# A change to a kernel

A Trainium2 kernel in raw Bass. Each change is traced through the code before it is run; then its result is given, and at the end why.

## The inputs

From the reference program:

~~~python
kernel_name = 'mk_xattn_ffn_d1_seqx_r8_073fe8'
~~~

The reference program's inputs, by name, type and shape:

~~~text
x: float32 [8, 128, 256]
ctx_512: float32 [8, 128, 64]
L0_xattn_Wq: float32 [256, 256]
L0_xattn_Wkv_expand: float32 [512, 64]
L0_xattn_Wout: float32 [256, 256]
L0_ffn_gate_weight: float32 [8, 256]
L0_ffn_gate_lora_A: float32 [16, 256]
L0_ffn_gate_lora_B: float32 [8, 16]
L0_ffn_gate_up_proj: float32 [8, 256, 256]
L0_ffn_down_proj: float32 [8, 128, 256]
L0_ffn_gup_lora_A: float32 [8, 16, 256]
L0_ffn_gup_lora_B: float32 [8, 256, 16]
L0_ffn_down_lora_A: float32 [8, 16, 128]
L0_ffn_down_lora_B: float32 [8, 256, 16]
~~~

## The kernel

This version passes the check below. Parts that the changes do not touch are left out, as marked.

~~~python
import concourse.bass as bass
from concourse import mybir
from contextlib import ExitStack
F32 = mybir.dt.float32
F32R = mybir.dt.float32r
BF16 = mybir.dt.bfloat16
ALU = mybir.AluOpType
ACT = mybir.ActivationFunctionType
AX = mybir.AxisListType
def cross_attention_moe_kernel(nc, x, ctx_kv, Wq, Wkv, Wout, gate_w, gate_A, gate_B,
                               gate_up, down, gup_A, gup_B, down_A, down_B, out):
    P = 128
    B, S, H = x.shape
    L = ctx_kv.shape[2]
    HD = 16
    NH = H // HD
    E = gate_w.shape[0]
    R = gate_A.shape[0]
    I = down.shape[1]
    HC = H // P
    NT = B
    GT = 4
    NG = NT // GT
    GN = GT * P
    NC = NH // 4
    VW = HD + 1
    SLOTS_Q = (0, 0, 0, 1, 1, 2)
    SLOTS_K = (0, 1, 2, 0, 1, 0)
    NS = len(SLOTS_Q)
    KS = NS * HD
    KM = KS + 3
    SCALE = 0.25
    LORA = 2.0
    EPS = 1e-5
    MASKED = -2.0 ** 127
    ONE_ONE = 1.00193786621093750
    ORDER = (2, 3, 0, 1)
    ROUTER_AT = GT + 1
    HEAD_AT = lambda i: i % HC * (NH // HC) + i // HC
    NM = (HC + 1) * E // 2
    EARLY = 6
    MERGE_BANK = lambda n: (3, 3, 4, 6, 3, 4)[n] if n < EARLY else (4, 6)[n % 2]
    MERGE_STEPS = (NM - EARLY) // 2
    ctx = ExitStack()
    with ctx:
        def sb(name, shape, dt=F32):
            return ctx.enter_context(nc.sbuf_tensor(name, shape, dt))
        def sem(name):
            return ctx.enter_context(nc.semaphore(name))
# ... lines 50 to 80 left out
        dn_hi = sb("dn_hi", [P, E, H], F32R)
        probsT = sb("probsT", [P, 2, NH, P])
        q_st = sb("q_st", [KM, 3, NH, P], BF16)
        k_st = sb("k_st", [KM, 3, NH, P], BF16)
        v_sb = sb("v_sb", [P, NT, NH, VW])
        xT_hi = sb("xT_hi", [P, HC, NT * P], F32R)
        xT_lo = sb("xT_lo", [P, HC, NT * P], F32R)
# ... lines 88 to 94 left out
        minus_half = sb("minus_half", [P, NT])
        m_sb = sb("m_sb", [P, 2, NH])
        m_rest = sb("m_rest", [P, NH])
        m_parts = sb("m_parts", [P, 3, NH], BF16)
        mT = sb("mT", [3 * NH, P], BF16)
        oT_sb = sb("oT_sb", [P, 4, P])
        r_den = sb("r_den", [P, NH])
        o_nat = sb("o_nat", [P, NH, HD])
        oT_hi = sb("oT_hi", [P, HC, P], F32R)
        oT_lo = sb("oT_lo", [P, HC, P], F32R)
# ... lines 105 to 110 left out
        earlier = sb("earlier", [P, E, E])
# ... lines 112 to 120 left out
        w_parts = sb("w_parts", [P, GT, 3, E], BF16)
        wT = sb("wT", [3 * E, NG, GN], BF16)
        pick = sb("pick", [3 * E, E, P], BF16)
        dnA_bd = raw[:, :].rearrange("p (e n) -> p e n", e=E)
        with nc.sbuf_tensor("upA_bd", [P, E, H], F32) as upA_bd:
# ... lines 126 to 128 left out
        with ExitStack() as early:
            def sbe(name, shape, dt=F32):
                return early.enter_context(nc.sbuf_tensor(name, shape, dt))
# ... lines 132 to 137 left out
        qk_dram = nc.dram_tensor("qk_parts", (2, NT, 3, HD, NH // HC, HC, P), BF16, kind="Internal").ap()
        bank = [ctx.enter_context(nc.psum_tensor(f"bank{i}", [P, 512], F32)) for i in range(8)]
        X2_BANK = lambda t: (bank[7][:, HC * P:2 * HC * P] if t < NT - 1 else bank[5][:, 0:HC * P])\
            .rearrange("p (a n) -> p a n", a=HC)
        QK_BANK = lambda j: bank[(5, 6, 7, 2)[j]]
        QK_PART = lambda j, t: parts[:, j // HC, t, :, j % HC, :]
        def merge_slice(w_up, w_dn, n):
            if n < HC * E // 2:
                c, e0 = divmod(2 * n, E)
                return w_up[:, c, e0:e0 + 2, :]
            e0 = 2 * n - HC * E
            return w_dn[:, e0:e0 + 2, :]
# ... lines 150 to 154 left out
        def S_(name):
            if name not in made:
                made[name] = sem(name)
            return made[name]
# ... lines 159 to 166 left out
        def _(sp):
            for g in range(NG):
                if g == 0:
                    sp.dma_start(x_sb[:, 0:GT, :], x_v[:, 0:GT, :]).then_inc(ld["x0"], 16)
                    sp.dma_start(wkv_raw, wkv_v).then_inc(ld["wkv"], 16)
                    sp.dma_start(ctx_sb[:, :, :], ctx_v).then_inc(ld["ctx"], 16)
                    sp.dma_start(wq_raw, Wq.rearrange("(c p) h -> p c h", p=P)).then_inc(ld["wq"], 16)
                else:
                    sp.dma_start(x_sb[:, GT:NT, :], x_v[:, GT:NT, :]).then_inc(ld["x1"], 16)
            sp.dma_start(upA_raw[:, :], gup_A.rearrange("e r h -> (e r) h")).then_inc(ld["upA"], 16)
# ... lines 177 to 188 left out
            def write_parts(g, which):
                sp.wait_ge(S_("k_part3" if which else "q_part3"), HC * (g + 1))
                for t in range(3):
                    dst = qk_dram[which, g * GT:(g + 1) * GT, t].rearrange("t d h c n -> (d h) t (c n)")
                    sp.dma_start(dst, parts[:, which, t, :, :, :].rearrange("p t c n -> p t (c n)"))\
                        .then_inc(S_("k_written" if which else "q_written"), 16)
            def load_stack(b):
                if b >= 3:
# ... lines 197 to 203 left out
                for part, (first, count) in enumerate(((0, 3), (3, 2), (5, 1))):
                    src = qk_dram[0, b, part].rearrange("d h c n -> d (h c n)")[None].to_broadcast([count, HD, NH * P])
                    dst = q_st[first * HD:(first + count) * HD, b % 3, :, :].rearrange("p h n -> p (h n)")
                    sp.dma_start(dst, src).then_inc(stack_loaded[b % 3], 16)
            def load_max(b):
                sp.wait_ge(S_("mT_copied"), b + 1)
                sp.dma_start(q_st[KS:KM, b % 3, :, :], mT[:, :]).then_inc(m_loaded[b % 2], 16)
            write_parts(0, 1)
            write_parts(0, 0)
# ... lines 213 to 217 left out
            for b in range(NT):
                if b + 1 < NT:
                    load_max(b + 1)
                if b + 3 < NT:
                    load_stack(b + 3)
            for g in range(NG):
                for k in range(2):
                    sp.wait_ge(S_("out_ready"), 2 * g + k + 1)
                    t0 = g * GT + 2 * k
                    sp.dma_start(out_v[:, t0:t0 + 2, :], x_sb[:, t0:t0 + 2, :]).then_inc(S_("stored"), 16)
            sp.wait_ge(S_("stored"), 16 * 2 * NG)
        @block.gpsimd
        def _(pool):
            step = [0]
            def link(ins):
                step[0] += 1
                ins.then_inc(S_("pool_chain"), 1)
                pool.wait_ge(S_("pool_chain"), step[0])
# ... lines 236 to 240 left out
            def k_third_parts(g):
                for i in range(HC):
                    pool.wait_ge(S_("part2"), 4 * g + i + 1)
                    pool.tensor_tensor(QK_PART(ORDER[i], 2), rest[:, i, :].rearrange("p (t n) -> p t n", t=GT),
                                       QK_PART(ORDER[i], 1), ALU.subtract).then_inc(S_("k_part3"), 1)
            def normaliser(which, lo, hi, name, n):
                pool.wait_ge(S_(name), n)
                link(pool.tensor_scalar(var_eps[:, lo:hi], mv[:, which, lo:hi, 1], EPS, None, ALU.add))
                pool.tensor_tensor(rstd[:, which, lo:hi], var_eps[:, lo:hi], minus_half[:, lo:hi], ALU.pow)\
                    .then_inc(S_("rstd1_ready" if which == 0 else "rstd2_ready"), 1)
            pool.wait_ge(S_("ident_made"), 1)
            pool.memset(k_st[KS:KM, :, :, :].bitcast(F32), ONE_ONE).then_inc(S_("k_ones"), 1)
# ... lines 253 to 282 left out
            def merge_low(n):
                if n == 0:
                    pool.wait_ge(S_("k_written"), 16 * 3 * NG)
                    pool.wait_ge(S_("q_written"), 16 * 3 * NG)
                    pool.wait_ge(S_("k_part3"), 2 * NG)
                    pool.wait_ge(S_("q_part3"), 2 * NG)
                    pool.wait_ge(S_("v_proj"), 2 * NG)
                    pool.wait_ge(S_("q_proj"), 2 * NG)
                pool.wait_ge(S_("highs_ready"), n + 1)
                pool.tensor_tensor(merge_slice(up_lo, dn_lo, n), merge_slice(up_w, dn_w, n),
                                   merge_slice(up_hi, dn_hi, n).bitcast(F32), ALU.subtract).then_inc(S_("lows_ready"), 1)
# ... lines 294 to 306 left out
        def _(act):
            def high(out_, in_, done, scale=1.0):
                act.activation(out_, in_, ACT.Copy, scale=scale).then_inc(S_(done), 1)
            def first_part(g, i):
                j = ORDER[i]
                act.wait_ge(S_("q_proj" if j < HC else "k_proj"), HC * g + j % HC + 1)
                if g:
                    act.wait_ge(S_("q_written" if j < HC else "k_written"), 16 * 3 * g)
                high(QK_PART(j, 0), QK_BANK(j)[:, :].rearrange("p (t n) -> p t n", t=GT), "part1")
            def second_part(g, i):
                act.wait_ge(S_("rest_ready"), 4 * g + i + 1)
                high(QK_PART(ORDER[i], 1), rest[:, i, :].rearrange("p (t n) -> p t n", t=GT), "part2")
            act.wait_ge(S_("wkv_T"), 1)
# ... lines 320 to 323 left out
            for ic in range(HC):
                high(wqT_hi[:, ic, :].rearrange("p (a d h) -> p a h d", a=HC, d=HD),
                     bank[2][:, ic * H:(ic + 1) * H].rearrange("p (a h d) -> p a h d", a=HC, d=HD), "wq_hi_ready", SCALE)
            for g in range(NG):
                act.wait_ge(S_("c_T"), g + 1)
                if g:
# ... lines 330 to 332 left out
                for ic in range(HC):
                    act.wait_ge(S_("x_T"), HC * g + ic + 1)
                    high(xT_hi[:, ic, xT_src(g)], bank[ic][:, :], "xT_hi_ready")
                first_part(g, 0)
                first_part(g, 1)
                for k in range(2):
                    act.wait_ge(S_("v_proj"), 2 * g + k + 1)
                    t0 = g * GT + 2 * k
                    high(v_sb[:, t0:t0 + 2, :, 0:HD],
                         bank[3 + k][:, :].rearrange("p (t h d) -> p t h d", t=2, d=HD), "v_ready")
                second_part(g, 0)
                second_part(g, 1)
                if g == 1:
                    act.wait_ge(S_("wo_T"), 1)
                    high(woT_hi[:, :, :].rearrange("p a n -> p (a n)"), bank[0][:, :], "wo_hi_ready")
                    act.wait_ge(S_("wr_T"), 1)
                    act.wait_ge(S_("wr_zero"), 2)
                    high(wr_hi[:, :, 0:E], bank[1][:, 0:HC * E].rearrange("p (a e) -> p a e", a=HC), "wr_hi_ready")
                first_part(g, 2)
                first_part(g, 3)
                second_part(g, 2)
                second_part(g, 3)
                if g == 0:
                    act.wait_ge(S_("gb_T"), 1)
                    high(gbT[:, :], bank[3][0:R, 0:E], "gbT_ready", LORA)
            def merge_high(n):
                act.wait_ge(S_("merged"), n + 1)
                high(merge_slice(up_hi, dn_hi, n), merge_slice(up_w, dn_w, n), "highs_ready")
            def copy_logits(g, bk):
                act.wait_ge(S_("lgT_ready"), g + 1)
                high(lgT[:, :], bk[0:E, :], "lgT_copied")
            def exp_logits(g):
                act.wait_ge(S_("lsub_ready"), g + 1)
                act.activation(lexp[:, :, :], lsub[:, :, :], ACT.Exp).then_inc(S_("lexp_ready"), 1)
            def copy_weights(g, bk):
                act.wait_ge(S_("wT_ready"), g + 1)
                act.activation(wT[:, g, :], bk[0:3 * E, 0:GN // 2].bitcast(BF16), ACT.Copy).then_inc(S_("wT_copied"), 1)
            def mT_copy(b):
                act.wait_ge(S_("mT_ready"), b + 1)
                if b:
                    act.wait_ge(m_loaded[(b - 1) % 2], 16 * ((b - 1) // 2 + 1))
                act.activation(mT[:, :], bank[5][0:3 * NH, 0:P // 2].bitcast(BF16), ACT.Copy).then_inc(S_("mT_copied"), 1)
            def exp_chunk(b, c):
                act.wait_ge(S_("sT_ready"), NC * b + c + 1)
                if b >= 2 and c == 0:
                    act.wait_ge(S_("pv_done"), b - 1)
                act.activation(probsT[:, b % 2, 4 * c:4 * c + 4, :].rearrange("p h n -> p (h n)"),
                               bank[2 + c % 2][:, :], ACT.Exp).then_inc(S_("exp_done"), 1)
            def silu_step(n):
                act.wait_ge(S_("gate_ready"), n + 1)
                if n >= 2:
                    act.wait_ge(S_("gated_ready"), n - 1)
                act.activation(silu[:, n % 2, :], bank[n % 2][:, :], ACT.Silu).then_inc(S_("silu_ready"), 1)
            def x2T_high(t):
                act.wait_ge(S_("x2_T"), t + 1)
                high(xT_hi[:, :, t * P:(t + 1) * P], X2_BANK(t), "x2T_hi")
            for n in range(EARLY // 2):
                merge_high(n)
            mT_copy(0)
            for b in range(NT + 1):
                if b < NT:
                    exp_chunk(b, 0)
                    exp_chunk(b, 1)
                if b == 0:
                    for n in range(EARLY // 2, EARLY):
                        merge_high(n)
                if b == NT:
                    copy_weights(0, bank[4])
                if b >= 2:
                    x2T_high(b - 2)
                if b == NT:
                    silu_step(1)
                if b < NT:
                    exp_chunk(b, 2)
                    exp_chunk(b, 3)
                if 1 <= b <= NT:
                    act.wait_ge(S_("o_T"), b)
                    if b >= 2:
                        act.wait_ge(S_("o_out"), b - 1)
                    high(oT_hi[:, :, :].rearrange("p a n -> p (a n)"), bank[6][:, 0:HC * P], "oT_hi_ready")
                if b < MERGE_STEPS:
                    merge_high(EARLY + 2 * b)
                if b < NT:
                    if b + 1 < NT:
                        mT_copy(b + 1)
                    act.wait_ge(S_("pv_done"), b + 1)
                    if b:
                        act.wait_ge(S_("on_ready"), b)
                    high(oT_sb[:, :, :].rearrange("p a n -> p (a n)"), bank[4][:, :], "oT_copied")
                if b < MERGE_STEPS:
                    merge_high(EARLY + 2 * b + 1)
                if b == NT - 1:
                    act.wait_ge(S_("lows_ready"), NM)
                    silu_step(0)
                if b == ROUTER_AT:
                    copy_logits(0, bank[6])
                if b == ROUTER_AT + 1:
                    exp_logits(0)
            for n in range(NG * E):
                k = n % 2
                act.wait_ge(S_("h_ready"), n + 1)
                if n >= 2:
                    act.wait_ge(S_("down_done"), n - 1)
                high(h_hi[:, k, :], h_f[:, k, :], "h_hi_ready")
                if n + 2 < NG * E:
                    silu_step(n + 2)
                if n == 0:
                    x2T_high(NT - 1)
                if n == 2:
                    copy_logits(1, bank[5])
                if n == 3:
                    exp_logits(1)
                if n == 5:
                    copy_weights(1, bank[5])
        @block.vector
        def _(dve):
            step = [0]
            def link(ins):
                step[0] += 1
                ins.then_inc(S_("dve_chain"), 1)
                dve.wait_ge(S_("dve_chain"), step[0])
            def low(out_, in_, hi, done, scale=1.0):
                dve.scalar_tensor_tensor(out=out_, in0=in_, scalar=scale, in1=hi.bitcast(F32), op0=ALU.mult,
                                         op1=ALU.subtract).then_inc(S_(done), 1)
            def norm_stats(which, t, done, src=None):
                link(dve.bn_stats(stats[:, which, t, :], x_sb[:, t, :]))
                dve.bn_aggr(mv[:, which, t, :], stats[:, which, t, :]).then_inc(S_(done), 1)
            def normalise(which, t, out_, done):
                dve.tensor_scalar(out_, x_sb[:, t, :], mv[:, which, t, 0:1], rstd[:, which, t:t + 1],
                                  ALU.subtract, ALU.mult).then_inc(S_(done), 1)
            def normalise_group(g):
                dve.wait_ge(S_("rstd1_ready"), g + 1)
                if g:
                    dve.wait_ge(S_("x_T"), HC * g)
                for t in range(GT):
                    normalise(0, g * GT + t, xhat[:, t, :], "xhat_ready")
# ... lines 469 to 471 left out
            def group_stats(g):
                dve.wait_ge(ld[f"x{g}"], 16)
                for t in range(g * GT, (g + 1) * GT):
                    norm_stats(0, t, "mv1_ready")
            def input_lows(g):
                dve.wait_ge(S_("cT_hi"), g + 1)
                low(cT[L:P, :], bank[4][L:P, :], cT[L:P, :], "cT_lo")
                for ic in range(HC):
                    dve.wait_ge(S_("xT_hi_ready"), HC * g + ic + 1)
                    low(xT_lo[:, ic, xT_src(g)], bank[ic][:, :], xT_hi[:, ic, xT_src(g)], "xT_lo_ready")
            def remainder(g, i):
                j = ORDER[i]
                dve.wait_ge(S_("part1"), 4 * g + i + 1)
                if g:
                    if i < HC:
                        dve.wait_ge(S_("k_part3"), HC * (g - 1) + i + 1)
                    else:
                        dve.wait_ge(S_("q_part3"), HC * (g - 1) + i - HC + 1)
                dve.tensor_tensor(rest[:, i, :].rearrange("p (t n) -> p t n", t=GT),
                                  QK_BANK(j)[:, :].rearrange("p (t n) -> p t n", t=GT), QK_PART(j, 0), ALU.subtract)\
                    .then_inc(S_("rest_ready"), 1)
            def q_third_part(g, i):
                dve.wait_ge(S_("part2"), 4 * g + i + 1)
                dve.tensor_tensor(QK_PART(ORDER[i], 2), rest[:, i, :].rearrange("p (t n) -> p t n", t=GT),
                                  QK_PART(ORDER[i], 1), ALU.subtract).then_inc(S_("q_part3"), 1)
            def merge(n):
                if n == 0:
                    dve.wait_ge(ld["up"], 32)
                if n == HC * E // 2:
                    dve.wait_ge(ld["dn"], 16)
                dve.wait_ge(S_("lora_product"), n + 1)
                w = merge_slice(up_w, dn_w, n)
                dve.tensor_tensor(w, bank[MERGE_BANK(n)][:, :].rearrange("p (e n) -> p e n", e=2), w, ALU.add)\
                    .then_inc(S_("merged"), 1)
            group_stats(0)
            dve.wait_ge(S_("wkv_hi_ready"), 2)
# ... lines 508 to 543 left out
            remainder(1, 3)
            for n in range(1, EARLY // 2):
                merge(n)
            def max_chunk(b, c):
                dve.wait_ge(S_("s_ready"), NC * b + c + 1)
                dve.reduce_max(m_sb[:, b % 2, 4 * c:4 * c + 4], bank[c % 2][:, :].rearrange("p (h n) -> p h n", h=4), AX.X)\
                    .then_inc(S_("max_done"), 1)
            def max_parts(b):
                m = m_sb[:, b % 2, :]
                dve.wait_ge(S_("max_done"), NC * (b + 1))
                if b:
                    dve.wait_ge(S_("mT_ready"), b)
                link(dve.tensor_scalar(m_parts[:, 0, :], m, -1.0, None, ALU.mult))
                link(dve.scalar_tensor_tensor(out=m_rest[:, :], in0=m, scalar=-1.0, in1=m_parts[:, 0, :],
                                              op0=ALU.mult, op1=ALU.subtract))
                link(dve.tensor_copy(m_parts[:, 1, :], m_rest[:, :]))
                dve.tensor_tensor(m_parts[:, 2, :], m_rest[:, :], m_parts[:, 1, :], ALU.subtract)\
                    .then_inc(S_("m_parts_ready"), 1)
            def route_logits(g):
                dve.wait_ge(S_("lg_ready"), g + 1)
                link(dve.tensor_copy(lg[:, :, :], bank[5][:, 0:GT * E].rearrange("p (t e) -> p t e", e=E)))
                link(dve.reduce_max(lmax[:, :], lg[:, :, :], AX.X))
                dve.tensor_tensor(lsub[:, :, :], lg[:, :, :], lmax[:, :, None].to_broadcast([P, GT, E]), ALU.subtract)\
                    .then_inc(S_("lsub_ready"), 1)
            def route_choose(g):
                other = lg[:, :, None, :].to_broadcast([P, GT, E, E])
                mine = lg[:, :, :, None].to_broadcast([P, GT, E, E])
                link(dve.tensor_tensor(above[:, :, :, :], other, mine, ALU.is_gt))
                link(dve.tensor_tensor(equal[:, :, :, :], other, mine, ALU.is_equal))
                link(dve.tensor_tensor(equal[:, :, :, :], equal[:, :, :, :],
                                       earlier[:, None, :, :].to_broadcast([P, GT, E, E]), ALU.mult))
                link(dve.tensor_tensor(above[:, :, :, :], above[:, :, :, :], equal[:, :, :, :], ALU.add))
                link(dve.reduce_sum(rank[:, :, :], above[:, :, :, :], AX.X))
                link(dve.tensor_scalar(chosen[:, :, :], rank[:, :, :], 1.5, None, ALU.is_lt))
            def route_weights(g):
                dve.wait_ge(S_("lexp_ready"), g + 1)
                link(dve.tensor_tensor(lpick[:, :, :], lexp[:, :, :], chosen[:, :, :], ALU.mult))
                link(dve.reduce_sum(lsum[:, :], lpick[:, :, :], AX.X))
                link(dve.reciprocal(linv[:, :], lsum[:, :]))
                link(dve.tensor_tensor(wts[:, :, :], lpick[:, :, :], linv[:, :, None].to_broadcast([P, GT, E]), ALU.mult))
                link(dve.tensor_copy(w_parts[:, :, 0, :], wts[:, :, :]))
                link(dve.tensor_tensor(w_rest[:, :, :], wts[:, :, :], w_parts[:, :, 0, :], ALU.subtract))
                link(dve.tensor_copy(w_parts[:, :, 1, :], w_rest[:, :, :]))
                dve.tensor_tensor(w_parts[:, :, 2, :], w_rest[:, :, :], w_parts[:, :, 1, :], ALU.subtract)\
                    .then_inc(S_("w_parts_ready"), 1)
            def add_residual(g):
                dve.wait_ge(S_("down_done"), (g + 1) * E)
                for k in range(2):
                    t0 = g * GT + 2 * k
                    dve.tensor_tensor(x_sb[:, t0:t0 + 2, :], bank[6 + k][:, :].rearrange("p (t n) -> p t n", t=2),
                                      x_sb[:, t0:t0 + 2, :], ALU.add).then_inc(S_("out_ready"), 1)
            def gate(n):
                k = n % 2
                if n == 0:
                    dve.wait_ge(S_("lows_ready"), NM)
                dve.wait_ge(S_("silu_ready"), n + 1)
                dve.wait_ge(S_("up_ready"), n + 1)
                dve.tensor_tensor(gated[:, k, :], bank[2 + k][:, :], silu[:, k, :], ALU.mult).then_inc(S_("gated_ready"), 1)
            def weigh(n):
                k = n % 2
                dve.wait_ge(S_("gated_ready"), n + 1)
                dve.wait_ge(S_("weight_ready"), n + 1)
                dve.tensor_tensor(h_f[:, k, :], bank[4][:, :], gated[:, k, :], ALU.mult).then_inc(S_("h_ready"), 1)
            for c in range(NC):
                max_chunk(0, c)
            max_parts(0)
            max_chunk(1, 0)
            max_chunk(1, 1)
            max_chunk(1, 2)
            q_third_part(1, 2)
            q_third_part(1, 3)
            for n in range(EARLY // 2, EARLY):
                merge(n)
            dve.wait_ge(S_("router_consts"), 1)
            def x2_normalise(t):
                dve.wait_ge(S_("rstd2_ready"), t + 1)
                if t:
                    dve.wait_ge(S_("x2_T"), t)
                normalise(1, t, x2hat[:, :], "x2hat_ready")
            def x2T_low(t):
                dve.wait_ge(S_("x2T_hi"), t + 1)
                low(xT_lo[:, :, t * P:(t + 1) * P], X2_BANK(t), xT_hi[:, :, t * P:(t + 1) * P], "x2T_lo")
            for b in range(NT + 1):
                if b + 1 < NT:
                    max_chunk(b + 1, 3)
                    max_parts(b + 1)
                if b >= 2:
                    x2_normalise(b - 2)
                if b == NT:
                    gate(0)
                if 1 <= b <= NT:
                    dve.wait_ge(S_("on_ready"), b)
                    on = bank[5][:, :].rearrange("p (h w) -> p h w", h=NH)
                    link(dve.reciprocal(r_den[:, :], on[:, :, HD]))
                    dve.tensor_tensor(o_nat[:, :, :], on[:, :, 0:HD], r_den[:, :, None].to_broadcast([P, NH, HD]), ALU.mult)\
                        .then_inc(S_("o_nat_ready"), 1)
                if b + 2 < NT:
                    max_chunk(b + 2, 0)
                if b < MERGE_STEPS:
                    merge(EARLY + 2 * b)
                if b >= 2:
                    x2T_low(b - 2)
                if 1 <= b <= NT:
                    dve.wait_ge(S_("oT_hi_ready"), b)
                    low(oT_lo[:, :, :].rearrange("p a n -> p (a n)"), bank[6][:, 0:HC * P],
                        oT_hi[:, :, :].rearrange("p a n -> p (a n)"), "oT_lo_ready")
                if b + 2 < NT:
                    max_chunk(b + 2, 1)
                if 1 <= b <= NT:
                    t = b - 1
                    if b == ROUTER_AT + 2:
                        route_choose(0)
                    if b == NT:
                        weigh(0)
                    dve.wait_ge(S_("o_out"), b)
                    link(dve.tensor_tensor(x_sb[:, t, :], bank[7][:, 0:H], x_sb[:, t, :], ALU.add))
                    norm_stats(1, t, "mv2_ready")
                if b < MERGE_STEPS:
                    merge(EARLY + 2 * b + 1)
                if b + 2 < NT:
                    max_chunk(b + 2, 2)
                if b == ROUTER_AT + 1:
                    route_logits(0)
                if b == ROUTER_AT + 2:
                    route_weights(0)
            for n in range(NG * E):
                g, e = divmod(n, E)
                k = n % 2
                if n:
                    weigh(n)
                if n + 1 < NG * E:
                    gate(n + 1)
                if n == 1:
                    x2T_low(NT - 1)
                if n == E:
                    add_residual(0)
                dve.wait_ge(S_("h_hi_ready"), n + 1)
                dve.tensor_tensor(h_lo[:, k, :], h_f[:, k, :], h_hi[:, k, :].bitcast(F32), ALU.subtract)\
                    .then_inc(S_("h_lo_ready"), 1)
                if n == 0:
                    x2_normalise(NT - 1)
                if n == 3:
                    route_logits(1)
                    route_choose(1)
                if n == 4:
                    route_weights(1)
            add_residual(1)
        @block.tensor
        def _(pe):
            def products(out_, pairs, done=None, start=True, stop=True, **kw):
                for i, (a, m) in enumerate(pairs):
                    last = pe.matmul(out_, a, m, start=start and i == 0, stop=stop and i == len(pairs) - 1, **kw)
                if done:
                    last.then_inc(S_(done), 1)
            def transpose_twice(out_, in_):
                pe.transpose(out_[0:L, :], in_, ident[:, :])
                return pe.matmul(out_[L:P, :], in_, ident[:, :], start=True, stop=True)
# ... lines 701 to 705 left out
            def context_T(g):
                if g == 0:
                    pe.wait_ge(ld["ctx"], 16)
                else:
                    pe.wait_ge(S_("v_ready"), 2 * g)
                for t in range(GT):
                    last = transpose_twice(bank[4][:, t * P:(t + 1) * P], ctx_sb[:, g * GT + t, :])
                last.then_inc(S_("c_T"), 1)
            def x_T(g):
                pe.wait_ge(S_("xhat_ready"), GT * (g + 1))
                if g:
                    pe.wait_ge(S_("xT_lo_ready"), HC * g)
                for ic in range(HC):
                    for t in range(GT):
                        last = pe.transpose(bank[ic][:, t * P:(t + 1) * P], xhat[:, t, ic * P:(ic + 1) * P], ident[:, :])
                    last.then_inc(S_("x_T"), 1)
            def kv_proj(g):
# ... lines 723 to 727 left out
                if g:
                    pe.wait_ge(S_("rest_ready"), 4 * g)
                    pe.wait_ge(S_("v_ready"), 2 * g)
                for oc in range(HC):
                    cols = slice(oc * P, (oc + 1) * P)
                    products(QK_BANK(HC + oc)[:, :], [(wkv_hi[:, cols], cT[:, :]), (wkv_lo[:, cols], cT[:, :])], "k_proj")
                if g:
                    pe.wait_ge(S_("merged"), 1)
                for k in range(2):
                    for t in range(2):
                        tok = slice((2 * k + t) * P, (2 * k + t + 1) * P)
                        products(bank[3 + k][:, t * H:(t + 1) * H],
                                 [(cT[:, tok], wkv_hi[:, H:2 * H]), (cT[:, tok], wkv_lo[:, H:2 * H])],
                                 "v_proj" if t else None)
            def q_proj(g):
                pe.wait_ge(S_("xT_lo_ready"), HC * (g + 1))
                for oc in range(HC):
                    cols = slice(oc * P, (oc + 1) * P)
                    products(QK_BANK(oc)[:, :],
                             [(w[:, ic, cols], xt[:, ic, xT_src(g)]) for ic in range(HC)
                              for w, xt in ((wqT_hi, xT_hi), (wqT_hi, xT_lo), (wqT_lo, xT_hi))], "q_proj")
            pe.wait_ge(ld["wq"], 16)
            for ic in range(HC):
                for oc in range(HC):
                    last = pe.transpose(bank[2][:, ic * H + oc * P:ic * H + (oc + 1) * P],
                                        wq_raw[:, oc, ic * P:(ic + 1) * P], ident[:, :])
            last.then_inc(S_("wq_T"), 1)
            context_T(0)
            x_T(0)
            kv_proj(0)
            q_proj(0)
            x_T(1)
            context_T(1)
            pe.wait_ge(ld["gate"], 48)
            pe.wait_ge(S_("v_ready"), 2)
            pe.transpose(bank[3][0:R, 0:E], gb_raw[:, :], ident[0:E, 0:E]).then_inc(S_("gb_T"), 1)
            pe.wait_ge(S_("gbT_ready"), 1)
            pe.wait_ge(ld["upB"], 32)
            pe.wait_ge(ld["dnB"], 32)
            for k, b_raw in enumerate((upB_raw, dnB_raw)):
                for c in range(HC):
                    last = pe.transpose(bank[3][:, k * H + c * P:k * H + (c + 1) * P],
                                        b_raw[:, c, :, :].rearrange("p e r -> p (e r)"), ident[:, :])
            last.then_inc(S_("lora_T"), 1)
            def lora_product(n):
                if n == 0:
                    pe.wait_ge(S_("lora_ready"), 1)
                    pe.wait_ge(S_("upA_spread"), 1)
                if n == 1:
                    pe.wait_ge(S_("v_ready"), 2 * NG)
                if n == 3:
                    pe.wait_ge(S_("rest_ready"), 4 * NG)
                if EARLY // 2 < n <= EARLY + 1:
                    pe.wait_ge(S_("merged"), (2, 3, 6, 4)[n - EARLY // 2 - 1])
                if n == HC * E // 2:
                    pe.wait_ge(S_("dnA_spread"), 1)
                for k in range(2):
                    out_ = bank[MERGE_BANK(n)][:, k * H:(k + 1) * H]
                    if n < HC * E // 2:
                        c, e0 = divmod(2 * n, E)
                        pair = (upA_bd[:, e0 + k, c * P:(c + 1) * P], loraBT[:, 0, :])
                    else:
                        pair = (dnA_bd[:, 2 * n - HC * E + k, :], loraBT[:, 1, :])
                    products(out_, [pair], "lora_product" if k else None)
            lora_product(0)
            kv_proj(1)
            pe.wait_ge(ld["wo"], 16)
            pe.wait_ge(S_("xT_lo_ready"), HC * NG)
            for ic in range(HC):
                for oc in range(HC):
                    last = pe.transpose(bank[0][:, ic * H + oc * P:ic * H + (oc + 1) * P],
                                        wo_raw[:, oc, ic * P:(ic + 1) * P], ident[:, :])
            last.then_inc(S_("wo_T"), 1)
            for ic in range(HC):
                products(bank[1][:, ic * E:(ic + 1) * E],
                         [(gw_raw[:, ic * P:(ic + 1) * P], ident[0:E, 0:E]), (ga_raw[:, ic * P:(ic + 1) * P], gbT[:, :])],
                         "wr_T" if ic else None)
            q_proj(1)
            for n in range(1, EARLY // 2):
                lora_product(n)
            def s_chunk(b, c):
                n = NC * b + c
                if c == 0:
                    pe.wait_ge(stack_loaded[b % 3], 16 * 6 * (b // 3 + 1))
                if b == 0 and c == 0:
                    pe.wait_ge(S_("wo_lo_ready"), 1)
                    pe.wait_ge(S_("wr_lo_ready"), 1)
                if n >= 2:
                    pe.wait_ge(S_("max_done"), n - 1)
                pe.matmul(bank[c % 2][:, :], ident_b[:, :], causal[:, :, :].rearrange("p h n -> p (h n)"),
                          start=True, stop=True, skip_group_check=True)
                for j in range(4):
                    h = 4 * c + j
                    last = pe.matmul(bank[c % 2][:, j * P:(j + 1) * P], q_st[0:KS, b % 3, h, :], k_st[0:KS, b % 3, h, :],
                                     start=False, stop=True, skip_group_check=True)
                last.then_inc(S_("s_ready"), 1)
            def sT_chunk(b, c):
                n = NC * b + c
                if c == 0:
                    pe.wait_ge(m_loaded[b % 2], 16 * (b // 2 + 1))
                if n == 1:
                    pe.wait_ge(S_("merged"), 5)
                if n >= 2:
                    pe.wait_ge(S_("exp_done"), n - 1)
                for j in range(4):
                    h = 4 * c + j
                    last = pe.matmul(bank[2 + c % 2][:, j * P:(j + 1) * P], k_st[0:KM, b % 3, h, :], q_st[0:KM, b % 3, h, :],
                                     start=True, stop=True)
                last.then_inc(S_("sT_ready"), 1)
            def max_T(b):
                if b == 0:
                    pe.wait_ge(S_("rest_ready"), 4 * NG)
                pe.wait_ge(S_("m_parts_ready"), b + 1)
                pe.transpose(bank[5][0:3 * NH, 0:P // 2].bitcast(BF16), m_parts[:, :, :].rearrange("p t h -> p (t h)"),
                             ident_b[:, :]).then_inc(S_("mT_ready"), 1)
            def lgT(g, bk):
                pe.wait_ge(S_("x2T_lo"), GT * (g + 1))
                products(bk[:, :], [(w[:, ic, :], xt[:, ic, xT_src(g)]) for ic in range(HC)
                                    for w, xt in ((wr_hi, xT_hi), (wr_hi, xT_lo), (wr_lo, xT_hi))], "lgT_ready")
            def lg_T(g):
                pe.wait_ge(S_("lgT_copied"), g + 1)
                for t in range(GT):
                    last = pe.transpose(bank[5][:, t * E:(t + 1) * E], lgT_rows[:, t * P:(t + 1) * P], ident[0:E, 0:E])
                last.then_inc(S_("lg_ready"), 1)
            def w_T(g, bk):
                pe.wait_ge(S_("w_parts_ready"), g + 1)
                for t in range(GT):
                    last = pe.transpose(bk[0:3 * E, t * P // 2:(t + 1) * P // 2].bitcast(BF16),
                                        w_parts[:, t, :, :].rearrange("p k e -> p (k e)"), ident_b[:, :])
                last.then_inc(S_("wT_ready"), 1)
            def gate_up_half(n, half, done):
                g, e = divmod(n, E)
                cols = slice(half * I, (half + 1) * I)
                products(bank[2 * half + n % 2][:, :],
                         [(w[:, ic, e, cols], xt[:, ic, xT_src(g)]) for ic in range(HC)
                          for w, xt in ((up_hi, xT_hi), (up_hi, xT_lo), (up_lo, xT_hi))], done)
            def gate_step(n):
                if n >= 2:
                    pe.wait_ge(S_("silu_ready"), n - 1)
                gate_up_half(n, 0, "gate_ready")
            def up_step(n):
                if n >= 2:
                    pe.wait_ge(S_("gated_ready"), n - 1)
                gate_up_half(n, 1, "up_ready")
            def weight_step(n):
                g, e = divmod(n, E)
                if e == 0:
                    pe.wait_ge(S_("wT_copied"), g + 1)
                if n:
                    pe.wait_ge(S_("h_ready"), n)
                products(bank[4][:, :], [(pick[:, e, :], wT[:, g, :])], "weight_ready")
            def down_step(n):
                g, e = divmod(n, E)
                k = n % 2
                pe.wait_ge(S_("h_lo_ready"), n + 1)
                if n == 0:
                    pe.wait_ge(S_("mv2_ready"), NT)
                    pe.wait_ge(S_("x2T_lo"), NT - 1)
                if e == 0 and g:
                    pe.wait_ge(S_("out_ready"), 2 * g)
                for t in range(GT):
                    tok = slice(t * P, (t + 1) * P)
                    for i, (a, w) in enumerate(((h_hi, dn_hi), (h_hi, dn_lo), (h_lo, dn_hi))):
                        last = pe.matmul(bank[6 + t // 2][:, (t % 2) * H:(t % 2 + 1) * H], a[:, k, tok], w[:, e, :],
                                         start=e == 0 and t % 2 == 0 and i == 0, stop=e == E - 1 and i == 2,
                                         skip_group_check=True)
                last.then_inc(S_("down_done"), 1)
            pe.wait_ge(S_("causal_made"), 1)
            pe.wait_ge(S_("k_ones"), 1)
            pe.wait_ge(S_("v_ones"), 1)
            for c in range(NC):
                s_chunk(0, c)
            s_chunk(1, 0)
            max_T(0)
            s_chunk(1, 1)
            s_chunk(1, 2)
            for n in range(EARLY // 2, EARLY):
                lora_product(n)
            def x2_T(t):
                pe.wait_ge(S_("x2hat_ready"), t + 1)
                for ic in range(HC):
                    last = pe.transpose(X2_BANK(t)[:, ic, :], x2hat[:, ic * P:(ic + 1) * P], ident[:, :])
                last.then_inc(S_("x2_T"), 1)
            for b in range(NT + 1):
                if b + 1 < NT:
                    s_chunk(b + 1, 3)
                if b == NT:
                    pe.wait_ge(S_("exp_done"), NC * NT)
                    up_step(0)
                    up_step(1)
                if b < NT:
                    sT_chunk(b, 0)
                if b < NT:
                    sT_chunk(b, 1)
                if 1 <= b <= NT:
                    pe.wait_ge(S_("oT_copied"), b)
                    if b < NT:
                        pe.wait_ge(S_("mT_copied"), b + 1)
                    if b == ROUTER_AT + 2:
                        pe.wait_ge(S_("lsub_ready"), 1)
                    for c in range(4):
                        last = pe.transpose(bank[5][:, c * P:(c + 1) * P], oT_sb[:, c, :], ident[:, :])
                    last.then_inc(S_("on_ready"), 1)
                if b + 2 < NT:
                    s_chunk(b + 2, 0)
                if b < MERGE_STEPS:
                    lora_product(EARLY + 2 * b)
                if b == NT:
                    w_T(0, bank[4])
                if b >= 2:
                    x2_T(b - 2)
                if b == NT:
                    weight_step(0)
                if b < NT:
                    sT_chunk(b, 2)
                    sT_chunk(b, 3)
                if 1 <= b <= NT:
                    pe.wait_ge(S_("o_nat_ready"), b)
                    if b == ROUTER_AT + 1:
                        pe.wait_ge(S_("lgT_copied"), 1)
                    if b <= MERGE_STEPS:
                        pe.wait_ge(S_("merged"), EARLY + 2 * b)
                    for ic in range(HC):
                        last = pe.transpose(bank[6][:, ic * P:(ic + 1) * P],
                                            o_nat[:, :, :].rearrange("p h d -> p (h d)")[:, ic * P:(ic + 1) * P], ident[:, :])
                    last.then_inc(S_("o_T"), 1)
                if b + 1 < NT:
                    max_T(b + 1)
                if b + 2 < NT:
                    s_chunk(b + 2, 1)
                if b == NT - 1:
                    pe.wait_ge(S_("lows_ready"), NM)
                    pe.wait_ge(S_("max_done"), NC * NT)
                    gate_step(0)
                if 1 <= b <= NT:
                    pe.wait_ge(S_("oT_lo_ready"), b)
                    if b >= 2:
                        pe.wait_ge(S_("x2T_lo"), b - 1)
                    products(bank[7][:, 0:H], [(a[:, ic, :], w[:, ic, :]) for ic in range(HC)
                                               for a, w in ((oT_hi, woT_hi), (oT_hi, woT_lo), (oT_lo, woT_hi))], "o_out")
                if b == NT - 1:
                    gate_step(1)
                if b == ROUTER_AT:
                    lgT(0, bank[6])
                if b < MERGE_STEPS:
                    lora_product(EARLY + 2 * b + 1)
                if b + 2 < NT:
                    s_chunk(b + 2, 2)
                if b < NT:
                    if b < MERGE_STEPS:
                        pe.wait_ge(S_("merged"), EARLY + 2 * b + 1)
                    for i in range(NH):
                        if i % 4 == 0:
                            pe.wait_ge(S_("probs_ready"), NC * b + i // 4 + 1)
                        if i == 0 and b:
                            pe.wait_ge(S_("oT_copied"), b)
                        h = HEAD_AT(i)
                        c, j = divmod(h, 4)
                        last = pe.matmul(bank[4][32 * j:32 * j + VW, c * P:(c + 1) * P], v_sb[:, b, h, :],
                                         probsT[:, b % 2, i, :], start=True, stop=True)
                    last.then_inc(S_("pv_done"), 1)
                if b == ROUTER_AT + 1:
                    pe.wait_ge(S_("mT_copied"), b + 2)
                    lg_T(0)
            for n in range(NG * E):
                if n + 2 < NG * E:
                    gate_step(n + 2)
                    up_step(n + 2)
                if n + 1 < NG * E and n != E - 1:
                    weight_step(n + 1)
                down_step(n)
                if n == E - 1:
                    weight_step(n + 1)
                if n == 0:
                    x2_T(NT - 1)
                if n == 1:
                    lgT(1, bank[5])
                if n == 2:
                    lg_T(1)
                if n == 4:
                    w_T(1, bank[5])
_INS = ["x", "ctx_512", "L0_xattn_Wq", "L0_xattn_Wkv_expand", "L0_xattn_Wout", "L0_ffn_gate_weight",
        "L0_ffn_gate_lora_A", "L0_ffn_gate_lora_B", "L0_ffn_gate_up_proj", "L0_ffn_down_proj",
        "L0_ffn_gup_lora_A", "L0_ffn_gup_lora_B", "L0_ffn_down_lora_A", "L0_ffn_down_lora_B"]
_OUT = ((8, 128, 256), "float32")
def kernel(**inputs):
    import numpy as _np
    import concourse.bacc as _bacc
    from concourse import mybir as _mybir
    from concourse.bass_utils import run_bass_kernel_spmd as _run
    nc = _bacc.Bacc("TRN2", target_bir_lowering=False, num_devices=1)
    arrays, args = {}, []
    for name in _INS:
        a = _np.ascontiguousarray(inputs[name])
        arrays[f"in_{name}"] = a
        args.append(nc.dram_tensor(f"in_{name}", a.shape, _mybir.dt.from_np(a.dtype), kind="ExternalInput").ap())
    args.append(nc.dram_tensor("out_0", _OUT[0], _mybir.dt.from_np(_np.dtype(_OUT[1])), kind="ExternalOutput").ap())
    cross_attention_moe_kernel(nc, *args)
    r = _run(nc, [arrays], core_ids=[0])
    return r.results[0]["out_0"]
~~~

## The check

Each version is built for the chip and then run in the instruction-level simulator with its race detector on. The run must end, and the outputs must be finite and agree with the reference within bounds. A version can fail by a data race, a semaphore race, a deadlock, NaN or inf, wrong values, a read of memory that it has not written, or a refusal by the build. The simulator fills memory that was never written with NaN and refuses most reads of bytes that still belong to an earlier tile.

## Change 1, to the kernel above

~~~diff
--- before.py
+++ after.py
@@ -371,7 +371,7 @@
                 act.wait_ge(S_("mT_ready"), b + 1)
                 if b:
                     act.wait_ge(m_loaded[(b - 1) % 2], 16 * ((b - 1) // 2 + 1))
-                act.activation(mT[:, :], bank[5][0:3 * NH, 0:P // 2].bitcast(BF16), ACT.Copy).then_inc(S_("mT_copied"), 1)
+                act.activation(mT[:, :], bank[6][0:3 * NH, HC * P:HC * P + P // 2].bitcast(BF16), ACT.Copy).then_inc(S_("mT_copied"), 1)
             def exp_chunk(b, c):
                 act.wait_ge(S_("sT_ready"), NC * b + c + 1)
                 if b >= 2 and c == 0:
@@ -396,6 +396,8 @@
                 if b == 0:
                     for n in range(EARLY // 2, EARLY):
                         merge_high(n)
+                if b + 1 < NT:
+                    mT_copy(b + 1)
                 if b == NT:
                     copy_weights(0, bank[4])
                 if b >= 2:
@@ -413,8 +415,6 @@
                 if b < MERGE_STEPS:
                     merge_high(EARLY + 2 * b)
                 if b < NT:
-                    if b + 1 < NT:
-                        mT_copy(b + 1)
                     act.wait_ge(S_("pv_done"), b + 1)
                     if b:
                         act.wait_ge(S_("on_ready"), b)
@@ -637,8 +637,6 @@
                     link(dve.reciprocal(r_den[:, :], on[:, :, HD]))
                     dve.tensor_tensor(o_nat[:, :, :], on[:, :, 0:HD], r_den[:, :, None].to_broadcast([P, NH, HD]), ALU.mult)\
                         .then_inc(S_("o_nat_ready"), 1)
-                if b + 2 < NT:
-                    max_chunk(b + 2, 0)
                 if b < MERGE_STEPS:
                     merge(EARLY + 2 * b)
                 if b >= 2:
@@ -647,6 +645,8 @@
                     dve.wait_ge(S_("oT_hi_ready"), b)
                     low(oT_lo[:, :, :].rearrange("p a n -> p (a n)"), bank[6][:, 0:HC * P],
                         oT_hi[:, :, :].rearrange("p a n -> p (a n)"), "oT_lo_ready")
+                if b + 2 < NT:
+                    max_chunk(b + 2, 0)
                 if b + 2 < NT:
                     max_chunk(b + 2, 1)
                 if 1 <= b <= NT:
@@ -776,7 +776,9 @@
                 if n == 1:
                     pe.wait_ge(S_("v_ready"), 2 * NG)
                 if n == 3:
-                    pe.wait_ge(S_("rest_ready"), 4 * NG)
+                    pe.wait_ge(S_("mT_copied"), 1)
+                if n == EARLY + 1:
+                    pe.wait_ge(S_("mT_copied"), 2)
                 if EARLY // 2 < n <= EARLY + 1:
                     pe.wait_ge(S_("merged"), (2, 3, 6, 4)[n - EARLY // 2 - 1])
                 if n == HC * E // 2:
@@ -837,8 +839,14 @@
             def max_T(b):
                 if b == 0:
                     pe.wait_ge(S_("rest_ready"), 4 * NG)
+                if b > 2:
+                    pe.wait_ge(S_("oT_lo_ready"), b - 2)
+                if 0 < b <= MERGE_STEPS + 1:
+                    pe.wait_ge(S_("merged"), EARLY + 2 * (b - 1) if b > 1 else 4)
+                if b == ROUTER_AT + 2:
+                    pe.wait_ge(S_("lgT_copied"), 1)
                 pe.wait_ge(S_("m_parts_ready"), b + 1)
-                pe.transpose(bank[5][0:3 * NH, 0:P // 2].bitcast(BF16), m_parts[:, :, :].rearrange("p t h -> p (t h)"),
+                pe.transpose(bank[6][0:3 * NH, HC * P:HC * P + P // 2].bitcast(BF16), m_parts[:, :, :].rearrange("p t h -> p (t h)"),
                              ident_b[:, :]).then_inc(S_("mT_ready"), 1)
             def lgT(g, bk):
                 pe.wait_ge(S_("x2T_lo"), GT * (g + 1))
@@ -921,15 +929,13 @@
                     sT_chunk(b, 1)
                 if 1 <= b <= NT:
                     pe.wait_ge(S_("oT_copied"), b)
-                    if b < NT:
-                        pe.wait_ge(S_("mT_copied"), b + 1)
                     if b == ROUTER_AT + 2:
                         pe.wait_ge(S_("lsub_ready"), 1)
                     for c in range(4):
                         last = pe.transpose(bank[5][:, c * P:(c + 1) * P], oT_sb[:, c, :], ident[:, :])
                     last.then_inc(S_("on_ready"), 1)
-                if b + 2 < NT:
-                    s_chunk(b + 2, 0)
+                if b + 1 < NT:
+                    max_T(b + 1)
                 if b < MERGE_STEPS:
                     lora_product(EARLY + 2 * b)
                 if b == NT:
@@ -943,17 +949,13 @@
                     sT_chunk(b, 3)
                 if 1 <= b <= NT:
                     pe.wait_ge(S_("o_nat_ready"), b)
-                    if b == ROUTER_AT + 1:
-                        pe.wait_ge(S_("lgT_copied"), 1)
-                    if b <= MERGE_STEPS:
-                        pe.wait_ge(S_("merged"), EARLY + 2 * b)
+                    pe.wait_ge(S_("mT_copied"), min(b + 2, NT))
                     for ic in range(HC):
                         last = pe.transpose(bank[6][:, ic * P:(ic + 1) * P],
                                             o_nat[:, :, :].rearrange("p h d -> p (h d)")[:, ic * P:(ic + 1) * P], ident[:, :])
                     last.then_inc(S_("o_T"), 1)
-                if b + 1 < NT:
-                    max_T(b + 1)
                 if b + 2 < NT:
+                    s_chunk(b + 2, 0)
                     s_chunk(b + 2, 1)
                 if b == NT - 1:
                     pe.wait_ge(S_("lows_ready"), NM)
@@ -987,7 +989,6 @@
                                          probsT[:, b % 2, i, :], start=True, stop=True)
                     last.then_inc(S_("pv_done"), 1)
                 if b == ROUTER_AT + 1:
-                    pe.wait_ge(S_("mT_copied"), b + 2)
                     lg_T(0)
             for n in range(NG * E):
                 if n + 2 < NG * E:
~~~

### Trace

1. The hunks in order.
   - ACT `mT_copy` reads `bank[6][0:48, 256:320]` instead of bank 5.
   - ACT `mT_copy(b + 1)` moves up, to after `exp_chunk(b, 1)`.
   - DVE `max_chunk(b + 2, 0)` moves to after the `oT_lo` subtraction.
   - `lora_product`: n == 3 swaps `rest_ready` 8 for `mT_copied` 1; n == 7 gains `mT_copied` 2.
   - `max_T` targets bank 6 and gains waits on `oT_lo_ready`, `merged`, `lgT_copied`.
   - PE `on` transposes lose their `mT_copied` wait; `max_T(b + 1)` moves ahead of `lora_product(EARLY + 2b)`.
   - PE `o_T` loses `lgT_copied` and `merged`, gains `mT_copied` min(b+2, NT); `s_chunk(b + 2, 0)` moves after it.
   - `lg_T(0)` loses `mT_copied`.

2. Constants. NT = 8, H = 256, HC = 2, NH = 16, NC = 4. The printed schedule (`copy_weights(1)` at n == 5, used at n == E) fits E = 8, so NM = 12, MERGE_STEPS = 3, ROUTER_AT = 5. The merges on bank 6 are n = 3, 7, 9, 11.

3. Operand legality. `HC * P:HC * P + P // 2` is columns 256..319 in fp32, which as BF16 is 128 elements, the width of the transpose output. It starts 4-byte aligned with unit step and even length, the form the Trainium skill's PSUM page says lands each element at its own address. Partitions 0..47 match 3·NH. The copy reads exactly what `max_T` wrote.

4. Does `max_T(0)` hit bank 6 while q_proj's output is still read? It waits `rest_ready` 8, so every `remainder` is done, and each came after its `part1` copy on ACT. Closed. `lora_product(3)` lost that wait, but sits behind `max_T(0)` on PE and waits `mT_copied` 1, so the copy out of bank 6 has completed before its full-bank write.

5. Does the early `max_T(1)`, in trip 0, collide with `merge(3)` reading bank 6? For b = 1 the wait is `merged` 4, which covers merge 0..3. Then `lora_product(7)` waits `merged` 4 and `mT_copied` 2, so it follows `mT_copy(1)`. Closed.

6. Trips 1 to 3. `max_T(2)` waits `merged` 6+2 = 8: merge(7) is done. `max_T(3)` waits 10, `max_T(4)` waits 12: merges 9 and 11 are done. `o_T` in trips 1, 2, 3 dropped `merged` 8, 10, 12, the same numbers that `max_T(2)`, `(3)`, `(4)` awaited earlier in the same trips on PE. The removed waits are thus covered.

7. ACT and DVE also collide in a bank, even reading. Can `mT_copy` overlap a DVE read of bank 6? In trip b, `max_T(b+1)` waits `oT_lo_ready` b-1, so trip b-1's `oT_hi` and `oT_lo` reads are over (the subtraction itself waits for `oT_hi_ready`). For `max_T(2)` no earlier `o_T` exists, so the `b > 2` guard is enough. The next bank-6 product for DVE is `o_T`, which waits `mT_copied` b+2, the copy just made. In trip 1 that is 3; in trip 6 it is 8; in trips 7 and 8 the minimum gives 8. `lora_product(9)` and `(11)` come after `o_out`, which waits `oT_lo_ready` b. No overlap remains.

8. Router. `lgT(0, bank[6])` in trip 5 fills the bank after that trip's `oT_lo_ready` 5 and `mT_copied` 7. The next writer is `max_T(7)` in trip 6, whose b equals ROUTER_AT + 2 and which waits `lgT_copied` 1. `o_T` of trip 6 follows it on PE, so its removed wait is covered. ACT makes that copy at the end of trip 5, before `mT_copy(7)`, so no cycle.

9. Bank 5 now holds `on` and `lg`. Trip b's transposes follow the earlier trip's `o_nat_ready` wait on PE; the first follows `rest_ready` 8. `lg_T(0)` in trip 6 comes after `o_nat_ready` 6, and trip 7's `on` waits `lsub_ready` 1. No mT copy lives there any more, so both removed waits are unneeded.

10. Deadlock at the start? PE: `max_T(0)`, lora 3 waits ACT's `mT_copy(0)`. ACT runs merge_high 0..2, then that copy, needing only `mT_ready` 1. `sT_chunk(0, 0)` needs `load_max(0)`, which needs `mT_copied` 1. Then `max_T(1)` needs `m_parts_ready` 2, made by DVE at the top of trip 0 after `max_chunk(1, 3)`; `s_chunk(1, 3)` heads PE's trip 0. ACT's `mT_copy(1)` comes after exp 0 and 1, whose sT chunks precede `max_T(1)`. Then sT 2 and 3 need exp_done 1 and 2. It proceeds.

11. Middle trip, b = 2. PE: s_chunk(3,3), sT(2,0..1), `oT_copied` 2, on, `max_T(3)`, lora 10, x2_T(0), sT(2,2..3), `o_nat_ready` 2, `mT_copied` 4, o_T, s_chunk(4,0), s_chunk(4,1), `oT_lo_ready` 2. DVE: max_chunk(3,3), max_parts(3), x2_normalise(0), o_nat, merge(10), x2T_low(0), oT_lo, max_chunk(4,0), (4,1). ACT: exp, mT_copy(3), x2T_high(0), exp, oT_hi. s_chunk(4,0) is n = 16 and needs `max_done` 15, chunk (3,2) from the previous trip; s_chunk(4,1) needs 16, from this trip's top. No engine awaits something behind itself. The moved `max_chunk` matches the moved `s_chunk`, and the chunk order, hence the meaning of `max_done`, is unchanged.

12. SBUF reuse. `mT` is overwritten only after `m_loaded` for b-1. `m_parts` is rewritten only after `mT_ready`. `load_max(b+1)` writes slot (b+1)%3, last read by sT of b-2, which precedes `max_T(b+1)` on PE; matmuls complete in program order there. `load_max(b+2)` adds to `m_loaded[b % 2]` only after `max_T(b+2)`, which is behind sT(b,0)'s wait. `load_stack`'s waits are partly left out; the diff does not change them, and sT(b) still runs before anything that needs slot b+3.

13. Tail. `down_step(0)` writes bank 6 after `mv2_ready` 8, which follows `o_out` 8 and hence `oT_lo_ready` 8; the last mT copy is long past.

14. Forecast. The riskiest new access is `max_T` writing bank 6 amid merges, output transposes and router logits. Its `rest_ready`, `merged`, `oT_lo_ready` and `lgT_copied` waits, with `mT_copied` before `lora_product(3)`, `lora_product(7)` and `o_T`, order every neighbour. No cycle or stale value was found; a pass is expected.

Verdict before the run: it passes the check (chance of passing: 91 in 100).

### Result

The version passed the check.

## Why change 1 passed

A near version failed with a data race:

~~~text
PsumBankConflict: PSUM bank conflict (core 0): PE WRITE(bank6) and the earlier Activation READ(bank6) both use PSUM bank 6, partitions 0-31, and nothing orders them: the earlier instruction is Activation instruction #37 and engine PE is only synchronized with Activation instructions through #31.
Prior Instruction I-452 : ACT Activation wait:S[mT_ready]>=1 out=[dt.bfloat16@mT_set:[[128, 48], [1, 128]]] in=[dt.bfloat16@bank6_set+512:[[1024, 48], [1, 128]], 0, 1, 0] func=ActivationFunctionType.Copy  update:S[mT_copied]++1
[cut]
~~~

From that version to this one:

~~~diff
--- before.py
+++ after.py
@@ -777,5 +777,7 @@
                     pe.wait_ge(S_("v_ready"), 2 * NG)
                 if n == 3:
-                    pe.wait_ge(S_("rest_ready"), 4 * NG)
+                    pe.wait_ge(S_("mT_copied"), 1)
+                if n == EARLY + 1:
+                    pe.wait_ge(S_("mT_copied"), 2)
                 if EARLY // 2 < n <= EARLY + 1:
                     pe.wait_ge(S_("merged"), (2, 3, 6, 4)[n - EARLY // 2 - 1])
@@ -838,7 +840,7 @@
                 if b == 0:
                     pe.wait_ge(S_("rest_ready"), 4 * NG)
-                if b > 1:
-                    pe.wait_ge(S_("oT_lo_ready"), b - 1)
-                if 0 < b <= MERGE_STEPS:
+                if b > 2:
+                    pe.wait_ge(S_("oT_lo_ready"), b - 2)
+                if 0 < b <= MERGE_STEPS + 1:
                     pe.wait_ge(S_("merged"), EARLY + 2 * (b - 1) if b > 1 else 4)
                 if b == ROUTER_AT + 2:
~~~

The riskiest place is the shared use of bank 6: `mT_copy(0)` reads columns 256 to 319 of it on ACT, and `lora_product(3)` is a later PE write over the whole bank, since `MERGE_BANK(3)` is 6. Program order on PE puts `max_T(0)` first, but says nothing about when ACT finishes copying. `if n == 3: pe.wait_ge(S_("mT_copied"), 1)` closes that gap.

The near version waited there for `rest_ready` 8, which covers the q_proj remainders but not the copy. Its message names the ACT copy (`mT_ready`>=1, out `mT`, in `bank6_set+512`) as the earlier reader. The PE instruction is cut; it is likely `lora_product(3)`, the first bank 6 write after `max_T(0)`.

In the kernel before the change the copy read bank 5, so `rest_ready` sufficed. The added `mT_copied` 2 at n == 7 orders `mT_copy(1)` before `lora_product(7)` in the same way; no message shows a fault there.

The rule is the message's, that two engines on one bank and one set of partitions must be ordered; the Trainium skill's PSUM page states it per bank and quadrant, read or write.

On a chip. No chip run of this version is shown, and a pass in the simulator leaves that open.

The trace in hindsight. The forecast was right. Step 4 decided it: `lora_product(3)` "waits `mT_copied` 1", which is exactly the line whose absence failed in the near version.

Recounted: bank 6 merges are 3, 7, 9, 11; `max_T(2)`, `(3)`, `(4)` wait 8, 10, 12, the same as the removed `o_T` waits; `s_chunk(4, 0)` is n = 16 and waits `max_done` 15.

Step 2 infers E = 8 rather than reading it. Step 10 takes the call of `load_max(0)` from left-out lines, and step 12 says `load_stack` is partly unseen. The pass settles the doubts about cycles and reuse for the simulator only.

To carry over. When a change moves a PSUM tile to another bank, list each later access to that bank by another engine, read or write, and check that it is ordered after the tile's reader; a wait inherited from the bank's former contents need not cover the new reader.
